# Retuned list-scheduler weights for the five engine streams, one more ordering rule between output transposes, and one more load wait on the tensor engine

A Trainium2 kernel in raw Bass, reviewed for correctness before it was run.

## The reference

~~~python
import numpy as np
import jax
import jax.numpy as jnp
def _softmax(x, axis=-1):
    return jax.nn.softmax(x, axis=axis)
def _gelu(x):
    return jax.nn.gelu(x, approximate=True)
def _silu(x):
    return jax.nn.silu(x)
def _sigmoid(x):
    return jax.nn.sigmoid(x)
def _layernorm(x, axis=-1, eps=1e-05):
    m = jnp.mean(x, axis=axis, keepdims=True)
    v = jnp.var(x, axis=axis, keepdims=True)
    return (x - m) / jnp.sqrt(v + eps)
def _scatter_add(tgt, idx, src, axis=0):
    return tgt.at[idx].add(src)
def _segment_sum(src, seg, n):
    return jax.ops.segment_sum(src, seg, n)
kernel_name = 'mk_prb_d1_jaxref_r8_658770'
def setup_inputs(seed: int=0):
    np.random.seed(seed)
    _w = jnp.asarray
    def _L0_attn_setup():
        import jax, jax.numpy as jnp
        import numpy as np
        import itertools
        B, T, C, H = (2, 256, 128, 8)
        HD = C // H
        def _head_dirs():
            signs = [-1.0, 1.0]
            tri = np.array(list(itertools.product(signs, repeat=3)), dtype=np.float32)
            tri = tri / np.linalg.norm(tri, axis=1, keepdims=True)
            return jnp.asarray(tri[:H])
        key = jax.random.key(seed)
        ks = jax.random.split(key, 5)
        w = lambda k, sh: jax.random.normal(k, sh, dtype=jnp.float32) * 0.02
        return {'x': jax.random.normal(ks[0], (B, T, C), dtype=jnp.float32), 'Wq': w(ks[1], (H * 3, C)), 'Wk': w(ks[2], (H * 3, C)), 'Wv': w(ks[3], (C, C)), 'Wo': w(ks[4], (C, C)), 'scale': jnp.asarray(1.0 / np.sqrt(3.0), dtype=jnp.float32)}
    _L0_attn_in = _L0_attn_setup()
    def _L0_ffn_setup():
        import jax, jax.numpy as jnp
        import numpy as np
        def _bitlinear(x, w_latent):
            scale = jax.lax.stop_gradient(jnp.clip(jnp.mean(jnp.abs(w_latent), axis=1, keepdims=True), 1e-05, None))
            tern = jnp.clip(jnp.round(w_latent / scale), -1.0, 1.0)
            w = w_latent + jax.lax.stop_gradient(tern - w_latent)
            return x @ (w * scale).T
        key = jax.random.key(seed)
        ks = jax.random.split(key, 6)
        dim, hidden, rank = (128, 512, 16)
        B, S = (4, 512)
        x = jax.random.normal(ks[0], (B, S, dim), dtype=jnp.float32)
        w_fc = 0.02 * jax.random.normal(ks[1], (hidden, dim), dtype=jnp.float32)
        w_proj = 0.02 * jax.random.normal(ks[2], (dim, hidden), dtype=jnp.float32)
        u = 0.02 * jax.random.normal(ks[3], (hidden, rank), dtype=jnp.float32)
        v = 0.02 * jax.random.normal(ks[4], (rank, dim), dtype=jnp.float32)
        fast_b = jax.random.normal(ks[5], (rank, rank), dtype=jnp.float32)
        gate = jnp.float32(0.05)
        return {'x': x, 'fast_b': fast_b, 'w_fc': w_fc, 'w_proj': w_proj, 'u': u, 'v': v, 'gate': gate}
    _L0_ffn_in = _L0_ffn_setup()
    _d = {'L0_attn_x': _L0_attn_in['x'], 'L0_attn_Wq': _L0_attn_in['Wq'], 'L0_attn_Wk': _L0_attn_in['Wk'], 'L0_attn_Wv': _L0_attn_in['Wv'], 'L0_attn_Wo': _L0_attn_in['Wo'], 'L0_attn_scale': _L0_attn_in['scale'], 'L0_ffn_fast_b': _L0_ffn_in['fast_b'], 'L0_ffn_w_fc': _L0_ffn_in['w_fc'], 'L0_ffn_w_proj': _L0_ffn_in['w_proj'], 'L0_ffn_u': _L0_ffn_in['u'], 'L0_ffn_v': _L0_ffn_in['v'], 'L0_ffn_gate': _L0_ffn_in['gate']}
    _x0 = _d['L0_attn_x']
    _d['L0_attn_x'] = jax.random.normal(jax.random.fold_in(jax.random.key(seed), 1), (2, 1024, 128), dtype=_x0.dtype)
    del _x0
    return _d
def reference(L0_attn_x, L0_attn_Wq, L0_attn_Wk, L0_attn_Wv, L0_attn_Wo, L0_attn_scale, L0_ffn_fast_b, L0_ffn_w_fc, L0_ffn_w_proj, L0_ffn_u, L0_ffn_v, L0_ffn_gate):
    def _L0_attn_ref(x, Wq, Wk, Wv, Wo, scale):
        import jax, jax.numpy as jnp
        import numpy as np
        import itertools
        B, T, C, H = (2, 256, 128, 8)
        HD = C // H
        def _head_dirs():
            signs = [-1.0, 1.0]
            tri = np.array(list(itertools.product(signs, repeat=3)), dtype=np.float32)
            tri = tri / np.linalg.norm(tri, axis=1, keepdims=True)
            return jnp.asarray(tri[:H])
        Bb, Tt, Cc = x.shape
        dirs = _head_dirs()
        q3 = (x @ Wq.T).reshape(Bb, Tt, H, 3).transpose(0, 2, 1, 3)
        k3 = (x @ Wk.T).reshape(Bb, Tt, H, 3).transpose(0, 2, 1, 3)
        v = (x @ Wv.T).reshape(Bb, Tt, H, HD).transpose(0, 2, 1, 3)
        q_on_dir = jnp.einsum('bhtd,hd->bht', q3, dirs)
        k_on_dir = jnp.einsum('bhtd,hd->bht', k3, dirs)
        scores = jnp.einsum('bhtd,bhsd->bhts', q3, k3) * scale + q_on_dir[..., :, None] * k_on_dir[..., None, :]
        causal = jnp.tril(jnp.ones((Tt, Tt), dtype=bool))
        scores = jnp.where(causal, scores, -jnp.inf)
        attn = jax.nn.softmax(scores, axis=-1)
        out = jnp.einsum('bhts,bhsd->bhtd', attn, v)
        out = out.transpose(0, 2, 1, 3).reshape(Bb, Tt, Cc)
        return out @ Wo.T
    def _L0_ffn_ref(x, fast_b, w_fc, w_proj, u, v, gate):
        import jax, jax.numpy as jnp
        import numpy as np
        def _bitlinear(x, w_latent):
            scale = jax.lax.stop_gradient(jnp.clip(jnp.mean(jnp.abs(w_latent), axis=1, keepdims=True), 1e-05, None))
            tern = jnp.clip(jnp.round(w_latent / scale), -1.0, 1.0)
            w = w_latent + jax.lax.stop_gradient(tern - w_latent)
            return x @ (w * scale).T
        h = _bitlinear(x, w_fc) + gate * (x @ v.T @ fast_b.T @ u.T)
        r = jnp.maximum(h, 0.0)
        return _bitlinear(r * r, w_proj)
    x = L0_attn_x
    xn = _layernorm(x, axis=-1)
    x = x + _L0_attn_ref(xn, L0_attn_Wq, L0_attn_Wk, L0_attn_Wv, L0_attn_Wo, L0_attn_scale) + _L0_ffn_ref(xn, L0_ffn_fast_b, L0_ffn_w_fc, L0_ffn_w_proj, L0_ffn_u, L0_ffn_v, L0_ffn_gate)
    return x
_drawn_inputs = setup_inputs
def setup_inputs(seed=0):
    import zlib
    import numpy as np
    out = dict(_drawn_inputs(seed))
    spreads = {}
    factors = {'L0_attn_Wq': 8.0,
     'L0_attn_Wk': 8.0,
     'L0_attn_Wv': 8.0,
     'L0_attn_Wo': 8.0,
     'L0_ffn_fast_b': 8.0,
     'L0_ffn_w_fc': 4.266,
     'L0_ffn_w_proj': 3.242,
     'L0_ffn_u': 8.0,
     'L0_ffn_v': 8.0}
    for name, (base, spread) in spreads.items():
        noise = np.random.default_rng([zlib.crc32(name.encode()), seed]).standard_normal(out[name].shape)
        drawn = base * np.exp(spread * noise) if base else spread * noise
        out[name] = jnp.asarray(drawn.astype(out[name].dtype))
    for name, factor in factors.items():
        out[name] = (out[name] * factor).astype(out[name].dtype)
    return out
~~~

## The kernel before

This version passed the check below.

Parts that the change does not touch are left out, as marked.

~~~python
import concourse.bass as bass
from concourse import mybir
from contextlib import ExitStack
import numpy as np
B, T, C, H = 2, 1024, 128, 8
HD = C // H
HID, RANK = 512, 16
P = 128
NT = B * T // P
TPB = T // P
HG = 4
G = H // HG
CH = 512
NCH = T // CH
TPC = CH // P
NC = B * G * NCH
HC = HID // P
FP = HC // 2
NPART = 3
NQ = 3 * H
MROW = 3 * NPART * NPART
NEG = -1.0e30
LN_EPS = 1e-05
MIN_SCALE = 1e-05
PSLOTS = 5
TICK, WARM = 3.41, 1.275
VB, AB = 3, 2
CID, CMASK = 0, P
CDIR = 2 * P
CONE = CDIR + NQ
C16 = CONE + 2
HID16, HMASK16, HSEL16 = 0, P, 2 * P
HEND = HSEL16 + 8 * P
CEND = C16 + HEND // 2
# ... lines 35 to 53 left out
        k[3 * h:3 * h + 3, CDIR + 3 * h:CDIR + 3 * h + 3] = np.outer(dirs[h], dirs[h])
    for j in range(HG):
        k[32 * j + MROW:32 * j + MROW + NPART, CONE] = 1.0
    halves = np.concatenate([k[:, CID:CID + P], k[:, CMASK:CMASK + P], sel], axis=1)
    k[:, C16:] = np.ascontiguousarray((halves.view(np.uint32) >> 16).astype(np.uint16)).view(np.float32)
    return k
CHUNKS = [(0, 0, 0), (0, 1, 0), (0, 0, 1), (0, 1, 1), (1, 0, 1), (1, 1, 1), (1, 0, 0), (1, 1, 0)]
def coords(c):
    return CHUNKS[c]
def quarter(b, chunk):
    return b * NCH + chunk
def closing(q):
    return max(c for c in range(NC) if quarter(coords(c)[0], coords(c)[2]) == q)
def max_units(c):
    chunk = coords(c)[2]
    first = TPC * chunk
    groups = [(0, [(first + n, 0, CH)]) for n in range(TPC)] if chunk else []
    groups += [(chunk, [(first, 0, P), (first + 1, P, 2 * P)])]
    groups += [(chunk, [(first + n, 0, (n + 1) * P)]) for n in range(2, TPC)]
    return [(half, pair, tiles) for half, tiles in groups for pair in range(HG // 2)]
def steps(c):
    chunk = coords(c)[2]
    out = []
    for j in range(TPC * (chunk + 1)):
        first = max(0, P * (j - TPC * chunk))
        out.append((j, first, CH - first))
    return out
def diagonal(c, step):
    return steps(c)[step][0] >= TPC * coords(c)[2]
STEP0 = [sum(len(steps(k)) for k in range(c)) for c in range(NC + 1)]
QUARTERS = B * NCH
LAST = quarter(coords(NC - 1)[0], coords(NC - 1)[2])
LAST_ST = ("st", NC - 1, len(steps(NC - 1)) - 1, 1)
STEPS = [(c, n) for c in range(NC) for n in range(len(steps(c)))]
CLOSED = sorted(range(QUARTERS), key=closing)
def spec(item):
    kind, c = item[0], item[1]
    behind = [(kind, c - 1)] if kind in ("var", "std", "xn", "xT", "qk", "mid", "low", "v") and c else []
    if kind == "x":
        return 0, None, "dma", (3.3, 6.0, 10.5, 11.0)[c], []
    if kind == "fc":
        return 0, None, "dma", (5.5, 8.0)[c], []
    if kind == "mix":
        return 0, None, "dve", 0.2, [("fc", 0)]
    if kind == "weights":
        return {"wqk": (0.4, "v", "dve", 0.15, [("mix", 0)]), "wvo": (0.3, "v", "dve", 0.4, []),
                "lora_u": (0.3, "v", "dve", 0.6, []), "lora_b": (0.9, "v", "dve", 0.65, [("weights", "lora_u")]),
                "w1": (1.8, "v", "dve", 0.6, [("weights", "lora_b"), ("ternary", 0)]),
                "w2": (0.45, "v", "dve", 0.6, [("ternary", 1)])}[c]
    if kind == "ternary":
        return 0, None, "pool", 5.2, [("signs", c)]
    if kind == "signs":
        return 0, None, "dve", (2.5, 2.0)[c], [("fc", c)]
    if kind == "var":
        return 0, None, "dve", 1.5, [("x", c)] + behind
    if kind == "std":
        return 0, None, "act", 0.25, [("var", c if c == 0 else QUARTERS - 1)] + behind
    if kind == "rstd":
        return 0, None, "dve", 1.0, [("std", c)]
    if kind == "xn":
        return (0, None, "dve", 1.1, [("rstd", 0)]) if c == 0 else (0, None, "pool", 1.4, [("rstd", 1)] + behind)
    if kind == "xT":
        return 0.43, "a", "act", 0.5, [("xn", c)] + behind
    if kind == "qk":
        return 0.86, "v", "dve", 1.2, [("xT", c), ("weights", "wqk")] + behind + \
            ([("mid", c - 2), ("low", c - 2)] if c >= 2 else [])
    if kind == "mid":
        return 0, None, "act", 0.53, [("qk", c)] + behind
    if kind == "low":
        return (0, None, "dve", 0.65, [("mid", c)] + behind) if c == 0 else (0, None, "pool", 1.3, [("mid", c)] + behind)
    if kind == "sel":
        return 0.86, "a", "act", 1.1, [("low", c)]
    if kind == "v":
        return 0.86, "a", "act", 0.5, [("xT", c), ("weights", "wvo")] + behind
    if kind == "ffn":
        return 1.72, "a", "act", 0.93, [("weights", "w1"), ("xT", c // FP)]
    if kind == "square":
        return 0, None, "pool", 1.95, [("ffn", c)]
    if kind == "y0":
        return 0.88, "a" if item[2] == 0 else None, None, 0, \
            [("weights", "w2"), LAST_ST] + [("square", c * FP + j) for j in range(FP)]
    if kind == "y":
        if c == LAST:
            return 0.45, None, "dve", 0.35, [("oB", c)] + [("y0", c, n) for n in range(TPC)]
        return 2.2, "v", "dve", 0.35, [("oB", c), ("weights", "w2")] + [("square", c * FP + j) for j in range(FP)]
    if kind == "oB":
        return 0.43, "v", "dve", 0.6, [("oT", closing(c))]
    b, g, chunk = coords(c)
    if kind == "max":
        half, pair, tiles = max_units(c)[item[2]]
        deps = [("sel", quarter(b, k), g) for k in range(chunk + 1)] + ([("prep", c - 2)] if c >= 2 else [])
        keys = sum(k for _, _, k in tiles)
        return keys / 2400 + 0.003, "v", "dve", (0.115 if half == chunk else 0.08) * len(tiles) + keys / 960, deps
    if kind == "top":
        return 0, None, "dve", 0.15, [("max", c, len(max_units(c)) - 1)]
    if kind == "prep":
        return 0, None, "pool", 1.3, [("top", c)] + ([("maxT", c - 2)] if c >= 2 else [])
    if kind == "maxT":
        return 0.22, "v", "dve", 0.6, [("prep", c)]
    if kind == "st":
        step, pair = item[2:]
        n, cols = STEP0[c] + step, steps(c)[step][2]
        deps = [("maxT", c)]
        if n >= PSLOTS:
            deps.append(("pv",) + STEPS[n - PSLOTS])
        return cols / 2400 + 0.003, "a", "act", \
            0.075 + 2 * cols / 1200 + (1.3 if item[1:] == (0, 0, 0) else 0), deps
    if kind == "pv":
        deps = [("st", c, item[2], 1)] + [("v", quarter(b, k)) for k in range(chunk + 1)]
        if item[2] == 0 and c >= 1:
            deps.append(("ocopy", c - 1))
        return 4 * steps(c)[item[2]][2] / 2400 + 0.02, None, None, 0, deps
    if kind == "ocopy":
        return 0, None, "act", 0.5, [("pv", c, len(steps(c)) - 1)] + ([("oT", c - 2)] if c >= 2 else [])
    assert kind == "oT"
    return 0.43, "v", "dve", 0.65, [("ocopy", c)]
IDLE = {("weights", "wqk"): 12, ("xT", 0): 7, ("qk", 0): 2, ("sel", 0, 0): 6}
SWITCH, ISSUE = 0.09, 0.05
PASSED = {"maxima": 0.75, "scores": 0.8, "values": -3.9, "first": -0.5, "second": -0.3, "norms": 0.25, "tokens": 0.5, "later": 0.5,
          "hidden": 0.7, "project": 1.05, "maxima_T": 0.9, "sums": 0.8, "outs": 0.65}
LEADS = {"maxima": 0.18, "later": 0.95, "hidden": 0.89}
def schedule():
    maxima, scores, sums, outs = [], [], [], []
    for c in range(NC):
        maxima += [("max", c, u) for u in range(len(max_units(c)))] + [("top", c), ("prep", c)]
        for n in range(len(steps(c))):
            scores += [("st", c, n, 0), ("st", c, n, 1)]
        sums += [("pv", c, n) for n in range(len(steps(c)))] + [("ocopy", c)]
        outs.append(("oT", c))
        q = quarter(coords(c)[0], coords(c)[2])
        if c == closing(q):
            outs += [("oB", q)] + [("y", q, half) for half in range(2)]
    begun = [("y0", LAST, n) for n in range(TPC)]
    sums = sums[:-2] + [begun[0]] + sums[-2:] + [begun[1], outs[-4], begun[2], outs[-3], begun[3]] + outs[-2:]
    outs = outs[:-4]
    def prologue(q):
        return [("xT", q), ("qk", q), ("mid", q), ("low", q)] + [("sel", q, g) for g in range(G)] + [("v", q)]
    opening = [("x", q) for q in range(QUARTERS)] + [("fc", 0), ("fc", 1)] \
        + [("var", 0), ("std", 0), ("rstd", 0), ("xn", 0), ("mix", 0), ("weights", "wqk"), ("xT", 0), ("signs", 0),
           ("qk", 0), ("mid", 0), ("low", 0), ("ternary", 0), ("sel", 0, 0)]
    norms = [("var", q) for q in range(1, QUARTERS)] + [("std", 1), ("rstd", 1)]
    tokens = [("xn", q) for q in range(1, QUARTERS)]
    early = [prologue(0)[5:], prologue(1)]
    late_tokens = [x for q in range(NCH, QUARTERS) for x in prologue(q)]
    hidden = [("weights", "lora_u"), ("weights", "lora_b"), ("weights", "w1")]
    project = [("signs", 1), ("ternary", 1), ("weights", "w2")]
    for f in range(QUARTERS * FP):
        hidden += [("ffn", f), ("square", f)]
    order, done = [], {}
    tick = [0.0, 0.0, False]
    array = {"mode": "full", "next": 1.3, "ends": [1.3] * HG}
    clock = {"dve": 0.0, "act": 0.0, "pool": 0.0}
    banks = {"v": [0.0] * VB, "a": [0.0] * AB}
    count = {"v": 0, "a": 0}
    def slots(item):
        return 2 if item[0] == "max" else 1
    def begins(item):
        kind = item[0]
        mode = {"max": "row", "st": "row", "pv": "column"}.get(kind, "full")
        pair = max_units(item[1])[item[2]][1] if kind == "max" else item[3] if kind == "st" else None
        groups = list(range(HG)) if pair is None else [2 * pair, 2 * pair + 1]
        at = max([array["next"]] + [array["ends"][h] for h in groups])
        if mode != array["mode"]:
            at = max(array["ends"]) + SWITCH
        return at, mode, groups
    def start(item):
        pe, ring, reader, cost, deps = spec(item)
        if any(d not in done for d in deps):
            return None
        at = max([0.0] + [done[d] for d in deps])
        if pe:
            at = max(at, begins(item)[0])
            if ring:
                for n in range(slots(item)):
                    at = max(at, banks[ring][(count[ring] + n) % len(banks[ring])])
        elif reader != "dma":
            at = max(at, clock[reader])
        return at
    def run(at, work):
        while work > 1e-9:
            while at >= tick[0] + TICK:
                tick[:] = tick[0] + TICK, 0.0, tick[1] >= WARM
            slow = 1 if tick[2] else 2
            part = min(work, (tick[0] + TICK - at) / slow)
            tick[1] += part
            at += part * slow
            work -= part
        return at
    def place(item):
        pe, ring, reader, cost, deps = spec(item)
        if item in IDLE:
            array["next"] = run(max(array["ends"]), IDLE[item] * 0.2135)
            array["ends"] = [array["next"]] * HG
        at = start(item)
        order.append(item)
        if pe:
            _, array["mode"], groups = begins(item)
            end = run(at, pe)
            array["next"] = at + ISSUE * len(groups)
            if item[0] == "st" and diagonal(*item[1:3]):
                end = run(end + SWITCH, 2 * P / 2400 + 0.006)
                array["mode"], array["next"], groups = "full", end, range(HG)
            for h in groups:
                array["ends"][h] = end
            at = end + 0.2
        for _ in range(slots(item)):
            if reader and reader != "dma":
                at = clock[reader] = max(clock[reader], at) + cost
            elif reader:
                at += cost
            if ring:
                banks[ring][count[ring] % len(banks[ring])] = at + 0.1
                count[ring] += 1
        done[item] = at + 0.1
    streams = {"maxima": maxima, "scores": scores, "values": [("weights", "wvo")], "first": early[0],
               "second": early[1], "norms": norms, "later": late_tokens, "tokens": tokens, "hidden": hidden,
               "project": project, "maxima_T": [("maxT", c) for c in range(NC)], "sums": sums, "outs": outs}
    for item in opening:
        place(item)
    works = {name: sum(spec(x)[0] + spec(x)[3] for x in stream) for name, stream in streams.items()}
    left = dict(works)
    def late(name):
        ahead = left["scores"] / works["scores"] - left[name] / works[name]
        return PASSED[name] + (20.0 if name in LEADS and ahead > LEADS[name] else 0.0)
    while any(streams.values()):
        best = None
        for name, stream in streams.items():
            if stream and (at := start(stream[0])) is not None:
                at += late(name)
                if best is None or at < best[0]:
                    best = (at, name)
        assert best is not None, streams
        item = streams[best[1]].pop(0)
        left[best[1]] -= spec(item)[0] + spec(item)[3]
        place(item)
    return order
ORDER = schedule()
VEC_UNITS = [y for x in ORDER if spec(x)[1] == "v" for y in ([x + (0,), x + (1,)] if x[0] == "max" else [x])]
ACT_UNITS = [x for x in ORDER if spec(x)[1] == "a"]
VEC_AT = {x: n for n, x in enumerate(VEC_UNITS)}
ACT_AT = {x: n for n, x in enumerate(ACT_UNITS)}
SEL_AT = {x: n for n, x in enumerate(x for x in ORDER if x[0] == "sel")}
def build(nc, x, Wq, Wk, Wv, Wo, scale, fast_b, w_fc, w_proj, u, v, gate, consts, out):
    f32, bf16 = mybir.dt.float32, mybir.dt.bfloat16
    ALU, ACT, AX = mybir.AluOpType, mybir.ActivationFunctionType, mybir.AxisListType
    ctx = ExitStack()
    with ctx:
        def sb(name, shape, dt=f32):
            return ctx.enter_context(nc.sbuf_tensor(name, shape, dt))
        def ps(name, shape):
            return ctx.enter_context(nc.psum_tensor(name, shape, f32))
        def sem(name):
            return ctx.enter_context(nc.semaphore(name))
# ... lines 307 to 333 left out
        V = sb("V", [P, NT, H, 32])
# ... lines 335 to 337 left out
        M16 = sb("M16", [P, 2, TPC, HG, 32], bf16)
        oT = sb("oT", [P, 2, CH])
        inv = sb("inv", [P, 2, TPC, HG])
        on, onT = sb("on", [P, QUARTERS, TPC, G, HG, HD]), sb("onT", [P, QUARTERS, CH])
# ... lines 342 to 346 left out
        ld_x = [sem(f"ld_x{i}") for i in range(4)]
        ld_id, ld_k, ld_16, ld_mask, ld_qk, ld_vo, ld_fc, ld_pj, ld_lora = (
            sem(n) for n in ("ld_id", "ld_k", "ld_16", "ld_mask", "ld_qk", "ld_vo", "ld_fc", "ld_pj", "ld_lora"))
        v_full, v_free, a_full, a_free = (sem(n) for n in ("v_full", "v_free", "a_full", "a_free"))
        o_copied = sem("o_copied")
# ... lines 352 to 363 left out
        def _(sp):
# ... lines 365 to 368 left out
            load_tokens(0)
            sp.dma_start(k_sb[:, CID:CID + P], consts[:, CID:CID + P]).then_inc(ld_id, 16)
            sp.dma_start(k_sb[:, CDIR:C16], consts[:, CDIR:C16]).then_inc(ld_k, 16)
            sp.dma_start(k_sb[:, C16:CEND], consts[:, C16:CEND]).then_inc(ld_16, 16)
# ... lines 373 to 452 left out
        def _(dve):
# ... lines 454 to 461 left out
            for item in ORDER:
# ... lines 463 to 474 left out
                elif kind == "mix":
                    dve.wait_ge(ld_qk, 48)
                    dve.wait_ge(ld_id, 16)
                    dve.wait_ge(ld_k, 16)
                    nc.vector.scalar_tensor_tensor(out=mix[:, :], in0=k_sb[0:NQ, CID:CID + NQ],
# ... lines 480 to 583 left out
                elif kind == "maxT":
# ... lines 585 to 587 left out
                    nc.vector.tensor_tensor(q, src[:, :], q, ALU.add).then_inc(v_free, 1)
                elif kind == "oT":
                    c = item[1]
                    b, g, chunk = coords(c)
# ... lines 592 to 599 left out
                elif kind == "y":
                    _, q, half = item
                    t0, n = q * TPC + half * TPC // 2, TPC // 2
                    if q != LAST:
                        src, done = filled(item)[:, 0:n * P], v_free
                    else:
                        dve.wait_ge(last_full, half + 1)
                        src, done = abank[ACT_AT[("y0", LAST, 0)] % AB][:, half, 0:n * P], last_summed
                    nc.vector.tensor_tensor(y_sb[:, t0:t0 + n, :], src.rearrange("p (n c) -> p n c", n=n),
                                            x_sb[:, t0:t0 + n, :], ALU.add).then_inc(done, 1)
        @block.scalar
        def _(act):
            def filled(unit):
                act.wait_ge(a_full, ACT_AT[unit] + 1)
                return abank[ACT_AT[unit] % AB]
            act.dma_start(Wq_sb[:, :], Wq).then_inc(ld_qk, 16)
            act.dma_start(Wk_sb[:, :], Wk).then_inc(ld_qk, 16)
            act.dma_start(scale_c[:, :], scale.to_broadcast([NQ, 1])).then_inc(ld_qk, 16)
            for item in ORDER:
                kind = item[0]
                if kind == "std":
                    s = slice(0, TPC) if item[1] == 0 else slice(TPC, NT)
                    act.wait_ge(var_ready, 1 if item[1] == 0 else QUARTERS)
                    nc.scalar.activation(std[:, s], var[:, s], ACT.Sqrt).then_inc(std_ready, 1)
                elif kind == "xT":
                    src = filled(item)
                    nc.scalar.copy(xnT[:, item[1] * CH:(item[1] + 1) * CH], src[:, 0, :]).then_inc(a_free, 1)
                elif kind == "qk":
                    q = item[1]
                    act.wait_ge(v_full, VEC_AT[item] + 1)
                    if q == 0:
                        act.wait_ge(parts_zero, 1)
                    nc.scalar.copy(part_hm[0:2 * NQ, q * CH:(q + 1) * CH],
                                   vbank[VEC_AT[item] % VB][0:2 * NQ, :]).then_inc(hi_ready, 1)
                elif kind == "mid":
                    q = item[1]
                    cols = slice(q * CH, (q + 1) * CH)
                    act.wait_ge(v_free, VEC_AT[("qk", q)] + 1)
                    nc.scalar.copy(part_hm[64:64 + 2 * NQ, cols], res[64:64 + 2 * NQ, q % 2, :]).then_inc(mid_ready, 1)
                elif kind == "sel":
                    _, q, g = item
                    cols = slice(q * CH, (q + 1) * CH)
                    act.wait_ge(keys_full, SEL_AT[item] + 1)
                    keys = abank[ACT_AT[item] % AB][:, 1, :]
                    nc.scalar.activation(Kr[:, g, cols], keys, ACT.Identity,
                                         bias=k_sb[:, CONE:CONE + 1]).then_inc(k_rows, 1)
                    nc.scalar.copy(Qr[:, g, cols], filled(item)[:, 0, :]).then_inc(a_free, 1)
                elif kind == "v":
                    q = item[1]
                    src = filled(item)
                    if q == 0:
                        act.wait_ge(ones_ready, 1)
                    nc.scalar.copy(V[:, q * TPC:(q + 1) * TPC, :, 0:HD],
                                   src[:, 0, :].rearrange("p (n h d) -> p n h d", h=H, d=HD)).then_inc(a_free, 1)
                elif kind == "ffn":
                    q, j = item[1] // FP, 2 * (item[1] % FP)
                    src = filled(item)
                    nc.scalar.activation(r2[:, j:j + 2, q * CH:(q + 1) * CH], src[:, :, :],
                                         ACT.Relu).then_inc(a_free, 1)
                elif kind == "st":
                    _, c, step, pair = item
                    n = STEP0[c] + step
                    cols = steps(c)[step][2]
                    if n >= PSLOTS and pair == 0:
                        act.wait_ge(pv_done, n - PSLOTS + 1)
                    src = filled(item)
                    nc.scalar.activation(Pr[:, n % PSLOTS, 2 * pair:2 * pair + 2, 0:cols], src[:, :, 0:cols],
                                         ACT.Exp).then_inc(a_free, 1)
                elif kind == "ocopy":
                    c = item[1]
                    act.wait_ge(pv_done, STEP0[c + 1])
                    if c >= 2:
                        act.wait_ge(v_full, VEC_AT[("oT", c - 2)] + 1)
                    nc.scalar.copy(oT[:, c % 2, :], obank[:, :]).then_inc(o_copied, 1)
        @block.tensor
        def _(pe):
            def empty(unit):
                if unit in VEC_AT:
                    n = VEC_AT[unit]
                    if n >= VB:
                        pe.wait_ge(v_free, n - VB + 1)
                    return vbank[n % VB]
                n = ACT_AT[unit]
                if n >= AB:
                    pe.wait_ge(a_free, n - AB + 1)
                return abank[n % AB]
            def vec_read(unit):
                pe.wait_ge(v_free, VEC_AT[unit] + 1)
            def act_read(unit):
                pe.wait_ge(a_free, ACT_AT[unit] + 1)
            def hidden_part(o, q, n, first):
                t = (q * TPC + n) * P
                at = n % 2 * P
                for j in range(HC):
                    nc.tensor.matmul(o[:, at:at + P], r2[:, j, t:t + P], w2T[:, j, :],
                                     start=j == 0 and first, stop=False)
            def keep_clock(n):
                zeros = mask_row[:, 0:CH // 2].bitcast(bf16)
                for _ in range(n):
                    nc.tensor.matmul(obank[:, :], zeros[:, 0:P], zeros, start=True, stop=True)
            pe.wait_ge(mask_zero, 1)
            for item in ORDER:
                kind = item[0]
                if item in IDLE:
                    keep_clock(IDLE[item])
                if kind == "weights":
                    o = empty(item)
                    if item[1] == "wqk":
                        pe.wait_ge(ld_id, 16)
                        pe.wait_ge(ld_qk, 48)
                        pe.wait_ge(mix_ready, 1)
                        nc.tensor.matmul(o[:, 0:NQ], Wq_sb[:, :], mix[:, :], start=True, stop=True)
                        last = nc.tensor.matmul(o[:, NQ:2 * NQ], Wk_sb[:, :], k_sb[0:NQ, CID:CID + NQ],
                                                start=True, stop=True)
                    elif item[1] == "wvo":
                        pe.wait_ge(ld_vo, 32)
                        nc.tensor.transpose(o[:, 0:P], Wv_sb[:, :], ident)
                        last = nc.tensor.transpose(o[:, P:2 * P], Wo_sb[:, :], ident)
                    elif item[1] == "lora_u":
                        pe.wait_ge(ld_lora, 64)
                        for j in range(HC):
                            last = nc.tensor.transpose(o[0:RANK, j * P:(j + 1) * P], u_sb[:, j, :], ident)
                    elif item[1] == "lora_b":
                        vec_read(("weights", "lora_u"))
                        last = nc.tensor.matmul(o[0:RANK, :], fb_sb[:, :], uT[:, :], start=True, stop=True)
                    elif item[1] == "w1":
                        pe.wait_ge(w1_ready, 1)
                        vec_read(("weights", "lora_b"))
                        for j in range(HC):
                            nc.tensor.matmul(o[:, j * P:(j + 1) * P], wfc_sb[:, j, :], ident, start=True, stop=False)
                            last = nc.tensor.matmul(o[:, j * P:(j + 1) * P], v_sb[:, :], loraB[:, j * P:(j + 1) * P],
                                                    start=False, stop=True)
                    else:
                        pe.wait_ge(w2_ready, 1)
                        for j in range(HC):
                            last = nc.tensor.transpose(o[:, j * P:(j + 1) * P], wpj_sb[:, j * P:(j + 1) * P], ident)
                    last.then_inc(v_full, 1)
                elif kind == "xT":
                    q = item[1]
                    o = empty(item)
                    pe.wait_ge(xn_ready, q + 1)
                    if q == 0:
                        pe.wait_ge(ld_id, 16)
                    for n in range(TPC):
                        last = nc.tensor.transpose(o[:, 0, n * P:(n + 1) * P], xn[:, q * TPC + n, :], ident)
                    last.then_inc(a_full, 1)
                elif kind == "qk":
                    q = item[1]
                    o = empty(item)
                    act_read(("xT", q))
                    vec_read(("weights", "wqk"))
                    nc.tensor.matmul(o[0:2 * NQ, :], wqkT[:, :], xnT[:, q * CH:(q + 1) * CH], start=True,
                                     stop=True).then_inc(v_full, 1)
                elif kind == "sel":
                    _, q, g = item
                    cols = slice(q * CH, (q + 1) * CH)
                    o = empty(item)
                    pe.wait_ge(ld_16, 16)
                    pe.wait_ge(mid_ready, q + 1)
                    pe.wait_ge(lo_ready, q + 1)
                    for side in (1, 0):
                        nc.tensor.matmul(o[:, side, :], sel16[:, 2 * side * G + g, :], part_hm[:, cols],
                                         start=True, stop=False)
                        last = nc.tensor.matmul(o[:, side, :], sel16[:, (2 * side + 1) * G + g, :],
                                                part_lo[:, cols], start=False, stop=True)
                        last.then_inc(keys_full if side else a_full, 1)
                elif kind == "v":
                    q = item[1]
                    o = empty(item)
                    act_read(("xT", q))
                    vec_read(("weights", "wvo"))
                    for n in range(TPC):
                        t = slice((q * TPC + n) * P, (q * TPC + n + 1) * P)
                        last = nc.tensor.matmul(o[:, 0, n * P:(n + 1) * P], xnT[:, t], wvoT[:, 0, :],
                                                start=True, stop=True)
                    last.then_inc(a_full, 1)
                elif kind == "ffn":
                    q, j = item[1] // FP, 2 * (item[1] % FP)
                    o = empty(item)
                    vec_read(("weights", "w1"))
                    act_read(("xT", q))
                    for k in range(2):
                        last = nc.tensor.matmul(o[:, k, :], w1T[:, (j + k) * P:(j + k + 1) * P],
                                                xnT[:, q * CH:(q + 1) * CH], start=True, stop=True)
                    last.then_inc(a_full, 1)
                elif kind == "max":
                    c = item[1]
                    b, g, chunk = coords(c)
                    half, pair, tiles = max_units(c)[item[2]]
                    if item[2] == 0:
                        act_read(("sel", quarter(b, chunk), g))
                        pe.wait_ge(k_rows, SEL_AT[("sel", quarter(b, chunk), g)] + 1)
                    o = [empty(item + (n,)) for n in range(2)]
                    k0 = b * T + half * CH
                    for i, at, keys in tiles:
                        q0 = b * T + i * P
                        for n in range(2):
                            r = slice(32 * (2 * pair + n), 32 * (2 * pair + n) + 32)
                            last = nc.tensor.matmul(o[n][:, at:at + keys], Qr[r, g, q0:q0 + P], Kr[r, g, k0:k0 + keys],
                                                    start=True, stop=True)
                            if i == tiles[-1][0]:
                                last.then_inc(v_full, 1)
                elif kind == "maxT":
                    c = item[1]
                    o = empty(item)
                    pe.wait_ge(prep_ready, c + 1)
                    for n in range(TPC):
                        last = nc.tensor.matmul(o[:, n * P:(n + 1) * P],
                                                M16[:, c % 2, n, :, :].rearrange("p j r -> p (j r)"), ident16[:, :],
                                                start=True, stop=True)
                    last.then_inc(v_full, 1)
                elif kind == "st":
                    _, c, step, pair = item
                    b, g, chunk = coords(c)
                    j, first, cols = steps(c)[step]
                    o = empty(item)
                    if step == 0 and pair == 0:
                        vec_read(("maxT", c))
                    q0 = b * T + chunk * CH + first
                    k0 = b * T + j * P
                    for n in range(2):
                        h = 2 * pair + n
                        r = slice(32 * h, 32 * h + 32)
                        last = nc.tensor.matmul(o[:, n, 0:cols], Kr[r, g, k0:k0 + P], Qr[r, g, q0:q0 + cols],
                                                start=True, stop=not diagonal(c, step))
                    if diagonal(c, step):
                        for n in range(2):
                            last = nc.tensor.matmul(o[:, n, 0:P], mask16[:, :], ident16[:, :], start=False, stop=True)
                    last.then_inc(a_full, 1)
                elif kind == "pv":
                    _, c, step = item
                    b, g, chunk = coords(c)
                    j, first, cols = steps(c)[step]
                    n = STEP0[c] + step
                    if step == 0:
                        act_read(("v", quarter(b, chunk)))
                        if c:
                            pe.wait_ge(o_copied, c)
                    act_read(("st", c, step, 1))
                    for h in range(HG):
                        last = nc.tensor.matmul(obank[32 * h:32 * h + 32, first:CH],
                                                V[:, b * TPB + j, HG * g + h, :], Pr[:, n % PSLOTS, h, 0:cols],
                                                start=step == 0, stop=step == len(steps(c)) - 1)
                    last.then_inc(pv_done, 1)
                elif kind == "oT":
                    c = item[1]
                    o = empty(item)
                    pe.wait_ge(o_copied, c + 1)
                    for n in range(TPC):
                        last = nc.tensor.transpose(o[:, n * P:(n + 1) * P], oT[:, c % 2, n * P:(n + 1) * P], ident)
                    last.then_inc(v_full, 1)
                elif kind == "oB":
                    q = item[1]
                    o = empty(item)
                    vec_read(("oT", closing(q)))
                    for n in range(TPC):
                        last = nc.tensor.transpose(o[:, n * P:(n + 1) * P],
                                                   on[:, q, n, :, :, :].rearrange("p g h d -> p (g h d)"), ident)
                    last.then_inc(v_full, 1)
                elif kind == "y0":
                    _, q, n = item
                    if n == 0:
                        last_pair = empty(item)
                        vec_read(("weights", "w2"))
                        pe.wait_ge(r2_ready, (q + 1) * FP)
                    hidden_part(last_pair[:, n // 2, :], q, n, first=n % 2 == 0)
                elif kind == "y":
                    _, q, half = item
                    o = last_pair[:, half, :] if q == LAST else empty(item)
                    vec_read(("oB", q))
                    vec_read(("weights", "w2"))
                    pe.wait_ge(r2_ready, (q + 1) * FP)
                    for n in range(2 * half, 2 * half + 2):
                        if q != LAST:
                            hidden_part(o, q, n, first=True)
                        at = n % 2 * P
                        last = nc.tensor.matmul(o[:, at:at + P], onT[:, q, n * P:(n + 1) * P],
                                                wvoT[:, 1, :], start=False, stop=q != LAST or n % 2 == 1)
                    last.then_inc(last_full if q == LAST else v_full, 1)
_INS = ["L0_attn_x", "L0_attn_Wq", "L0_attn_Wk", "L0_attn_Wv", "L0_attn_Wo", "L0_attn_scale", "L0_ffn_fast_b",
        "L0_ffn_w_fc", "L0_ffn_w_proj", "L0_ffn_u", "L0_ffn_v", "L0_ffn_gate"]
def kernel(**inputs):
# ... lines 882 to 887 left out
    for name in _INS:
# ... lines 889 to 892 left out
        args.append(nc.dram_tensor(f"in_{name}", a.shape, _mybir.dt.from_np(a.dtype), kind="ExternalInput").ap())
    k = constants()
    arrays["in_consts"] = k
    args.append(nc.dram_tensor("in_consts", k.shape, _mybir.dt.float32, kind="ExternalInput").ap())
    args.append(nc.dram_tensor("out_y", (B, T, C), _mybir.dt.float32, kind="ExternalOutput").ap())
# ... lines 898 to 901 left out
~~~

## The change

The kernel builds one global ORDER with a small timing model, and every engine walks that list in raw Bass with counted semaphores. The change replaces the priority offsets (`PASSED`) and lead limits (`LEADS`) with newly tuned values, so the streams interleave differently and the engines should idle less. Because the last output transpose sits in the `sums` stream while its predecessor sits in `outs`, a dependency `("oT", c - 1)` now fixes their order. The Wv/Wo transposes also wait for the identity load themselves, so they no longer lean on an earlier item.

~~~diff
--- before.py
+++ after.py
@@ -165,14 +165,14 @@
         return 4 * steps(c)[item[2]][2] / 2400 + 0.02, None, None, 0, deps
     if kind == "ocopy":
         return 0, None, "act", 0.5, [("pv", c, len(steps(c)) - 1)] + ([("oT", c - 2)] if c >= 2 else [])
     assert kind == "oT"
-    return 0.43, "v", "dve", 0.65, [("ocopy", c)]
+    return 0.43, "v", "dve", 0.65, [("ocopy", c)] + ([("oT", c - 1)] if c else [])
 IDLE = {("weights", "wqk"): 12, ("xT", 0): 7, ("qk", 0): 2, ("sel", 0, 0): 6}
 SWITCH, ISSUE = 0.09, 0.05
-PASSED = {"maxima": 0.75, "scores": 0.8, "values": -3.9, "first": -0.5, "second": -0.3, "norms": 0.25, "tokens": 0.5, "later": 0.5,
-          "hidden": 0.7, "project": 1.05, "maxima_T": 0.9, "sums": 0.8, "outs": 0.65}
-LEADS = {"maxima": 0.18, "later": 0.95, "hidden": 0.89}
+PASSED = {'maxima': 0.66, 'scores': 0.8, 'values': -13.11, 'first': 1.35, 'second': 0.76, 'norms': -0.39, 'tokens': -8.52, 'later': 0.87, 'hidden': 1.25,
+          'project': 1.1, 'maxima_T': 0.53, 'sums': 0.97, 'outs': 1.12}
+LEADS = {'maxima': 0.36, 'later': 1.2, 'hidden': 0.53}
 def schedule():
     maxima, scores, sums, outs = [], [], [], []
     for c in range(NC):
         maxima += [("max", c, u) for u in range(len(max_units(c)))] + [("top", c), ("prep", c)]
@@ -711,8 +711,9 @@
                         nc.tensor.matmul(o[:, 0:NQ], Wq_sb[:, :], mix[:, :], start=True, stop=True)
                         last = nc.tensor.matmul(o[:, NQ:2 * NQ], Wk_sb[:, :], k_sb[0:NQ, CID:CID + NQ],
                                                 start=True, stop=True)
                     elif item[1] == "wvo":
+                        pe.wait_ge(ld_id, 16)
                         pe.wait_ge(ld_vo, 32)
                         nc.tensor.transpose(o[:, 0:P], Wv_sb[:, :], ident)
                         last = nc.tensor.transpose(o[:, P:2 * P], Wo_sb[:, :], ident)
                     elif item[1] == "lora_u":
~~~

## The check

The check is the build for the chip, then a run in the instruction-level simulator with its race detector on. The run must end, and the outputs must be finite and agree with the reference within bounds. The ways it can end:

A. it passes
B. a data race: two accesses to the same memory (SBUF, PSUM or DRAM) that nothing orders, a PSUM bank conflict among them
C. a semaphore race: a wait that different increments can meet, or an increment or clear that is not ordered with a wait and can change what the wait sees
D. deadlock or hang: instructions wait on each other for ever, whether the build finds the cycle, the simulator stops, or the run times out
E. NaN or inf turns up in an output or on the way
F. wrong values: finite, but they differ from the reference by more than the check allows
G. a read of memory that was never written or still holds another tile's data, or an access out of bounds
H. the build refuses the kernel: no space, an operand or instruction that the hardware rules do not allow, or a check of the builder such as low-precision accumulation
I. the chip stops the program with an error

## The review, before the run

The arithmetic, buffers and shapes do not change. ORDER does, so the question is which waits were sound only under the old order.

**Token and key production (least trusted).** `first` (`sel 0 1`, `v 0`) goes from -0.5 to 1.35, and `second` from -0.3 to 0.76. So `sel 1 0` and `sel 1 1` may now precede `sel 0 1`, because `sel` has no `behind` rule.
- PE `max` waits only for `("sel", quarter(b, chunk), g)`, yet chunk 1 also reads chunk 0's `Kr`.
- For c=3 = (0,1,1) it waits for `sel 1 1` and needs `sel 0 1`. The `maxima` stream is in c order, and c=1 = (0,1,0) already made PE wait for `sel 0 1` on both `a_free` and `k_rows`. Safe.
- For c=2, c=0 waited for `sel 0 0`. Safe.
- For c=4 and c=5, quarters 2 and 3 share the `later` stream, so `sel 2 g` precedes `sel 3 g` and the counts cover it.
- `SEL_AT` and `ACT_AT` are recomputed from ORDER, and PE and ACT walk that same list.

**V.** `pv` waits for `v` of its own quarter only. `v` has a `behind` rule, so a higher quarter implies the lower ones. `ones_ready` is taken at `v 0`, which is always first.

**Counters fed by two engines.** These are `lo_ready` and `xn_ready`, judged from the model because the bodies are omitted. `low 0` and `xn 0` run on DVE inside the fixed `opening`. Pool's `low 1` needs `qk 1` from DVE, and Pool's `xn 1` needs `rstd 1` from DVE. Both come later in DVE order, so no early increment can satisfy a wait.

**Output transposes.** `outs[-4]` is `oT 7`, moved into `sums`; `oT 6` stays in `outs`. PE `oB` waits only for `oT closing(q)`, so `oT 7` ahead of `oT 6` would leave half of `on` uncovered. The new dependency forbids that. It adds no cycle: `oT 6` needs `ocopy 6`, which precedes `ocopy 7` in `sums`.

**y0 as the last "a" unit.** `y0` takes an `abank` but never increments `a_full` or `a_free`, so any later "a" unit would hang.
- `LAST_ST` forces all `st`, and through them the `sel`, before it. The `pv 7` items placed ahead of it have forced every `v`. Only `ffn 6` and `ffn 7` could trail.
- `hidden` is penalised only when more than 0.53 ahead of `scores`. Its limit lifts near 47% of the scores, around c=3 of 8.
- Scores therefore stall on `maxT`, and `ffn` fills those gaps long before c=7.
- Its accumulation is sound: `first=n % 2 == 0` starts each bank once. The Trainium skill's PSUM page says a start clears bits across the whole bank, so the second column block must not start again, and it does not.

**Rings.** `v_free` is incremented by DVE in VEC_UNITS order, and PE waits `n - VB + 1`. `a_free` is the same with AB=2. For `qk`, ACT's read of the v bank signals `hi_ready`, and the DVE subtraction depends on it.

**Double buffers.**
- `Pr`: `pv_done >= n - PSLOTS + 1`.
- `oT`: ACT waits `v_full` of `oT c-2`.
- `obank`: `o_copied >= c`.
- `res` and `M16` have matching rules in `spec` (`qk` on `mid`/`low` c-2, `prep` on `maxT` c-2).

**Deadlock.** Every visible wait names an item that `spec` or stream order puts earlier in ORDER, so the earliest unfinished item can always proceed. `wvo` is now early, and at worst PE stalls on `ld_vo`, a plain load.

**Added wait.** `ld_id` receives one increment of 16, and `wqk` in `opening` already waited for it, so it is redundant and harmless.

**Numerics and uninitialised reads.** No accumulation changes order within a bank. `keep_clock` writes `obank` only at items in `opening`.

Remaining doubt: omitted DVE and Pool bodies could hide a wait that only the old order made sufficient.

A 0.87, B 0.06, C 0.01, D 0.03, E 0.005, F 0.01, G 0.005, H 0.005, I 0.005

Forecast: A.

## The result

The version passed the check. It also gave the right result on a Trainium2 chip.

## An earlier try

An earlier version of this change produced NaN or inf:

~~~text
NonfiniteError: vbank0 has 32768 nan elements, 50%
~~~

From that version to this one:

~~~diff
--- before.py
+++ after.py
@@ -160,19 +160,19 @@
             0.075 + 2 * cols / 1200 + (1.3 if item[1:] == (0, 0, 0) else 0), deps
     if kind == "pv":
         deps = [("st", c, item[2], 1)] + [("v", quarter(b, k)) for k in range(chunk + 1)]
         if item[2] == 0 and c >= 1:
             deps.append(("ocopy", c - 1))
         return 4 * steps(c)[item[2]][2] / 2400 + 0.02, None, None, 0, deps
     if kind == "ocopy":
         return 0, None, "act", 0.5, [("pv", c, len(steps(c)) - 1)] + ([("oT", c - 2)] if c >= 2 else [])
     assert kind == "oT"
-    return 0.43, "v", "dve", 0.65, [("ocopy", c)]
+    return 0.43, "v", "dve", 0.65, [("ocopy", c)] + ([("oT", c - 1)] if c else [])
 IDLE = {("weights", "wqk"): 12, ("xT", 0): 7, ("qk", 0): 2, ("sel", 0, 0): 6}
 SWITCH, ISSUE = 0.09, 0.05
 PASSED = {'maxima': 0.66, 'scores': 0.8, 'values': -13.11, 'first': 1.35, 'second': 0.76, 'norms': -0.39, 'tokens': -8.52, 'later': 0.87, 'hidden': 1.25,
           'project': 1.1, 'maxima_T': 0.53, 'sums': 0.97, 'outs': 1.12}
 LEADS = {'maxima': 0.36, 'later': 1.2, 'hidden': 0.53}
 def schedule():
     maxima, scores, sums, outs = [], [], [], []
     for c in range(NC):
         maxima += [("max", c, u) for u in range(len(max_units(c)))] + [("top", c), ("prep", c)]
@@ -706,18 +706,19 @@
                     o = empty(item)
                     if item[1] == "wqk":
                         pe.wait_ge(ld_id, 16)
                         pe.wait_ge(ld_qk, 48)
                         pe.wait_ge(mix_ready, 1)
                         nc.tensor.matmul(o[:, 0:NQ], Wq_sb[:, :], mix[:, :], start=True, stop=True)
                         last = nc.tensor.matmul(o[:, NQ:2 * NQ], Wk_sb[:, :], k_sb[0:NQ, CID:CID + NQ],
                                                 start=True, stop=True)
                     elif item[1] == "wvo":
+                        pe.wait_ge(ld_id, 16)
                         pe.wait_ge(ld_vo, 32)
                         nc.tensor.transpose(o[:, 0:P], Wv_sb[:, :], ident)
                         last = nc.tensor.transpose(o[:, P:2 * P], Wo_sb[:, :], ident)
                     elif item[1] == "lora_u":
                         pe.wait_ge(ld_lora, 64)
                         for j in range(HC):
                             last = nc.tensor.transpose(o[0:RANK, j * P:(j + 1) * P], u_sb[:, j, :], ident)
                     elif item[1] == "lora_b":
                         vec_read(("weights", "lora_u"))
~~~

## Which parts matter

Each of these was run through the same check:

- the change without its part at lines 169 to 174 (from `return 0.43, "v", "dve", 0.65, [("ocopy", c)]`) of the kernel before: passed the check
- the change without its part at lines 715 to 715 (from `pe.wait_ge(ld_vo, 32)`) of the kernel before: passed the check

## Why

The values in `PASSED` and `LEADS` do not appear in any instruction. Together with the timing model and the dependencies in `spec`, they decide the order in which `schedule()` merges its streams, and the vector, scalar and tensor engine loops printed here then walk that one `ORDER`. Indices such as `VEC_AT`, `ACT_AT` and `SEL_AT` are recomputed from it. The risk is a wait that covers two producers only because the old order put one before the other.

**Output transposes.** This is the place where that happened.
- `CHUNKS` ends with (1, 0, 0) and (1, 1, 0), so c=6 and c=7 are the two head groups of quarter 2, which is `LAST`. `closing(2)` is 7.
- `oT 7` is moved into `sums` as `outs[-4]`, with `oB 2` behind it. `oT 6` stays in `outs`. No stream order ties the two together.
- PE waits before `oB` with `vec_read(("oT", closing(q)))`, which is a count on `v_free` up to `oT 7`. That count covers `oT 6` only if `oT 6` has the smaller `VEC_AT`.
- `[("oT", c - 1)] if c else []` supplies this. `start()` returns `None` until `oT 6` is in `done`, so `oT 6` is placed first. For c from 1 to 6 the new rule restates the order inside `outs`. It bites only at c=7.

**The runs decide.** The earlier try had the same new offsets, without this rule and without the added `ld_id` wait, and gave "vbank0 has 32768 nan elements, 50%".
- The part at lines 169 to 174 holds the rule and the new offsets together. Its removal restores the old offsets, and that version passed.
- The added wait was removed alone, which leaves the new offsets with the rule, and that passed too. The rule by itself therefore cures the new offsets.

The size of the NaN agrees. One missing head group is 64 of the 128 channels. After the transpose that is 64 partitions by 512 tokens, or 32768 of 65536 elements.

The two `wvo` transposes also write 256 columns by 128 partitions, the same number. A missing wait on their identity is ruled out by the run without the wait. The code rules it out as well: `wqk` is in `opening` and has already executed `pe.wait_ge(ld_id, 16)` on the same engine.

**Why the old offsets needed no rule.** Before, `outs` had 0.65 against 0.8 for `sums`, so at equal start times `outs` went first. Now `sums` has 0.97 against 1.12, so `sums` goes first. This fits the failure, but no run printed the order. How far behind `oT 7` the item `oT 6` landed in the earlier try, and whether an earlier item in `outs` held it back, is not settled.

**Other places the new order could have hurt.**
- `sel 1 1` may precede `sel 0 1`. For c=3, PE waits only for `sel 1 1`, but c=1 comes earlier in `maxima` and has already waited for `sel 0 1` through `act_read` and `k_rows`.
- `y0` takes a slot in the "a" ring without incrementing `a_full`. An "a" unit placed after it would wait in `filled` for a count that never comes. The passing run shows that this order does not do so. No line of `spec` ties `ffn` 6 and 7 ahead of `y0`, so another set of offsets could (not run).
- `Pr` is reused behind `act.wait_ge(pv_done, n - PSLOTS + 1)` and `obank` behind `pe.wait_ge(o_copied, c)`. Both indices follow c and step, not the merged order.

The DVE lines that write `on` are left out, so the write there and its tie to `v_free` are inferred from `oB`'s wait and from the runs.

## On a chip

The chip run gave the right result for this order, and nothing printed here points to a specific doubt, though a right result does not test timings that did not occur. The Trainium skill's page "PSUM — Partial Sum Buffer" says a collision on one bank and quadrant raises an error on the chip, and here only the counted waits in the code keep the engines apart. How an unwritten `on` would show up on a chip rests on nothing shown.

## The review in hindsight

The forecast was right. The deciding step was the one on output transposes: "`oT 7` ahead of `oT 6` would leave half of `on` uncovered. The new dependency forbids that." The earlier try bears it out, down to the half. It also called the added `ld_id` wait "redundant and harmless", which the run without it supports.

One step was weaker than it reads. That `ffn` 6 and 7 do not trail `y0` was argued from the lead limit of `hidden` and the stalls of the scores, "`ffn` fills those gaps long before c=7". No dependency enforces it, and the lead limit and the stalls do not give the placement of single items. The passing run closes the point for these offsets only. The review could have said that the rule missing there is of the same kind as the one the change adds for `oT`.

## What to carry to other kernels

When a change only retunes a scheduler's priorities, list every wait on a count that stands for more than one producer, and check that a dependency, not a priority, fixes the order of those producers. Look first where an item has been moved into another stream than its sibling. When a NaN count matches two places, as 32768 did here, use the runs with single parts removed, and read which lines each part really spans.
